# A change to a kernel

A Trainium2 kernel in raw Bass. Each change is traced through the code before it is run; then its result is given, and at the end why.

## The inputs

From the reference program:

~~~python
kernel_name = 'mk_adaln_ffn_d1_seqx_r8_a362b8'
~~~

The reference program's inputs, by name, type and shape:

~~~text
x: float32 [128, 32, 256]
itok_B_0_7: int32 [128]
fside_8xS_0: float32 [8, 32]
L0_cond_weights: float32 [8, 32, 32]
L0_ffn_gate_w: float32 [64, 256]
L0_ffn_w1: float32 [64, 176, 256]
L0_ffn_w2: float32 [64, 256, 176]
L0_ffn_w3: float32 [64, 176, 256]
L0_ffn_sw1: float32 [352, 256]
L0_ffn_sw2: float32 [256, 352]
L0_ffn_sw3: float32 [352, 256]
~~~

## The kernel

This version passes the check below. Parts that the changes do not touch are left out, as marked.

~~~python
import numpy as np
import concourse.bass as bass
from concourse import mybir
from contextlib import ExitStack
F32, I32, BF16, F16 = mybir.dt.float32, mybir.dt.int32, mybir.dt.bfloat16, mybir.dt.float16
F32R = mybir.dt.float32r
ACT, ALU, AX = mybir.ActivationFunctionType, mybir.AluOpType, mybir.AxisListType
B, C, T = 128, 32, 256
NSUB = 8
D = T
E, TOPK, INTER, CAP = 64, 6, 176, 128
SINTER = 2 * INTER
P = 128
N = B * C
NT = N // P
SPT = P // C
KD = D // P
GT = 4
NG = NT // GT
GTOK = GT * P
ROW = D + E
IH = INTER // 2
SCH = [(0, 128), (128, 128), (256, SINTER - 256)]
UNITS = 2 * len(SCH)
HTOK = GTOK // 2
EARLY = 5
NB = NG // 2
YSLOTS = 6
SPG = GTOK // C
SLOTS = 4
BUFS = 3
CW = C + 1
BIG = 3.0e38
GONE = -3.0e38
FLOOR = -87.3
UNCHOSEN = 64 * 128
HALF_N = N // 2
def wait(eng, sem, count):
    if not (isinstance(count, int) and count <= 0):
        eng.wait_ge(sem, count)
def wait_apart(eng, sem, count, passed):
    if not (isinstance(count, int) and count <= 0):
        eng.wait_ge(sem, count)
        eng.sem_inc(passed, 1)
def SLOT_OF(b, par):
    return (2 * b + par) % YSLOTS if isinstance(b, int) else b * -4 + (12 + par)
def build_adaln_moe(nc, x, subj, table, gate_t, w13_t, w2_t, sw13_t, sw2_t, out):
# ... lines 48 to 50 left out
    with ctx:
        def sb(name, shape, dt):
            return ctx.enter_context(nc.sbuf_tensor(name, shape, dt))
        def sem(name):
            return ctx.enter_context(nc.semaphore(name))
        rows_dram = nc.dram_tensor("rows_dram", (N, ROW), F32).ap()
        acc_dram = [nc.dram_tensor(f"acc{a}_dram", (N + CAP, D), F32).ap() for a in range(2)]
# ... lines 58 to 99 left out
        carry = sb("carry", [P, NG + 1, E], BF16)
# ... lines 101 to 137 left out
        ones = sb("ones", [P, P], BF16)
        zeros_h = sb("zeros_h", [P, P], F16)
# ... lines 140 to 148 left out
        bank = [ctx.enter_context(nc.psum_tensor(f"bank{i}", [P, 512], F32)) for i in range(8)]
# ... lines 150 to 156 left out
        cnt_ps = bank[6][:, 0:E]
        tab_ps = bank[7][:, 0:E]
# ... lines 159 to 180 left out
        xe_in = [sem(f"xe_in{i}") for i in range(SLOTS)]
        acc_added = [sem(f"acc_added{i}") for i in range(2)]
        acc_in = [sem(f"acc_in{i}") for i in range(BUFS)]
        block = ctx.enter_context(nc.Block())
        def over_bodies(eng, body):
            body(0)
            body(1)
            with eng.Fori(2, NB) as b:
                body(b)
            body(NB)
        def landed(e, slot):
            if isinstance(e, int):
                return ((e - SLOTS) // 2 + 1) * 16 if e >= SLOTS else 0
            return e * 8 - (SLOTS + slot % 2) * 8 + 16
        LATE = list(range(EARLY, NG))
        ORDER = [0, 1, 5, 2, 6, 7, 3, 4]
        AFTER = [(5, 5), (6, 0), (6, 3), (6, 5), (7, 1), (7, 4), (7, 5), None]
        @block.sync
        def _(sp):
            sp.dma_start(subj_sb[:, :], subj.to_broadcast([P, B])).then_inc(s["subj_in"], 16)
            sp.dma_start(table_sb[:, :, :], table.rearrange("(h p) w -> p h w", p=P)).then_inc(s["table_in"], 16)
            per = zeros.shape[1] // D
            acc_flat = [acc_dram[a][0:N, :].rearrange("(r p n) d -> r p (n d)", p=P, n=per) for a in range(2)]
            def load_group(g):
                sp.dma_start(x_all[:, g * GT:(g + 1) * GT, :], x_rows[:, g * GT:(g + 1) * GT, :]).then_inc(x_in[g % 2], 16)
            def store_scores(b):
                sp.wait_ge(s["score_done"], b + 1)
                sp.dma_start(rows_tiles[:, 2 * b * GT:2 * (b + 1) * GT, D:ROW],
                             scores.rearrange("p a q e -> p (a q) e")).then_inc(s["p_stored"], 16)
            def start_sum(g):
                sp.wait_ge(s["zadd_done"], g * 2 + 2)
                sp.dma_start(acc_tiles[0][:, g * GT:(g + 1) * GT, :], x_all[:, g * GT:(g + 1) * GT, :]).then_inc(s["acc_zero"], 16)
# ... lines 213 to 235 left out
            def load_expert(e, slot):
                wait(sp, s["ey_done"], e - SLOTS + 1)
                sp.dma_start(w13[:, slot, :, :], w13_t[bass.ds(e, 1)].rearrange("a p k n -> p (a k) n")).then_inc(w_in[slot], 16)
                sp.dma_start(w2[:, slot, :, :], w2_t[bass.ds(e, 1)].rearrange("a p k n -> p (a k) n")).then_inc(w_in[slot], 16)
# ... lines 240 to 248 left out
            def load_sums(n):
                g = ORDER[n]
                for a in range(2):
                    sp.dma_start(acc_sb[a][:, n % BUFS, :, :], acc_tiles[a][:, g * GT:(g + 1) * GT, :]).then_inc(acc_in[n % BUFS], 16)
            def store_result(g, tiles):
                i = g * GT + tiles[0]
                sp.dma_start(out_rows[:, i:i + len(tiles), :], x_all[:, i:i + len(tiles), :]).then_inc(s["out_stored"], 16)
# ... lines 256 to 269 left out
            for h in range(2):
                sp.wait_ge(s["zadd_done"], (NG - 1) * 2 + h + 1)
                store_result(NG - 1, range(2 * h, 2 * h + 2))
            sp.wait_ge(s["out_stored"], (NG + 1) * 16)
        @block.gpsimd
        def _(pool):
# ... lines 276 to 296 left out
            nc.gpsimd.iota(iota_c[:, :, :], [[1, P], [0, TOPK]], base=0, channel_multiplier=0,
                           allow_small_or_imprecise_dtypes=True).then_inc(s["consts"], 1)
            def left_of_h(g, u):
                m = SCH[u // 2][1]
                where = (slice(0, m), u // 2, slice((u % 2) * HTOK, (u % 2 + 1) * HTOK))
                pool.wait_ge(s["hThi_done"], g * UNITS + u + 1)
                nc.gpsimd.tensor_tensor(hTlo[where], hf[0:m, u % 2, :], hThi[where].bitcast(F32),
                                        ALU.subtract).then_inc(s["hTlo_done"], 1)
            def carry_of(g):
                pool.wait_ge(s["chosen_done"], g + 1)
                wait(pool, s["carry_done"], g)
                nc.gpsimd.tensor_tensor(pair[:, :, :], chosen[:, g * GT:g * GT + 2, :], chosen[:, g * GT + 2:g * GT + 4, :],
                                        ALU.add).then_inc(s["pair_done"], 1)
                pool.wait_ge(s["pair_done"], g + 1)
                nc.gpsimd.tensor_tensor(gsum[:, :], pair[:, 0, :], pair[:, 1, :], ALU.add).then_inc(s["gsum_done"], 1)
                pool.wait_ge(s["gsum_done"], g + 1)
                nc.gpsimd.tensor_tensor(carry[:, g + 1, :], carry[:, g, :],
                                        gsum[:, :], ALU.add).then_inc(s["carry_done"], 1)
            def scores_of(b):
                pool.wait_ge(s["recip_done"], b + 1)
                wait(pool, s["p_stored"], b * 16)
                nc.gpsimd.tensor_tensor(scores[:, :, :, :], exps[:, :, :, :],
                                        rsum[:, :, :].unsqueeze(3).to_broadcast([P, 2, GT, E]),
                                        ALU.mult).then_inc(s["score_done"], 1)
            def left_of_y(g, slot):
                pool.wait_ge(s["yhi_done"], g + 1)
                for k in range(KD):
                    where = (slice(None), k, slice(slot * GTOK, (slot + 1) * GTOK))
                    last = nc.gpsimd.tensor_tensor(ylo[where].rearrange("p (q c) -> p q c", q=GT), ytr[:, :, k, :],
                                                   yhi[where].bitcast(F32).rearrange("p (q c) -> p q c", q=GT), ALU.subtract)
                last.then_inc(s["ylo_done"], 1)
            for b in range(NB + 1):
                shared, cond = b > 0, b < NB
                if shared:
                    carry_of(b * 2 - 1)
                    left_of_h(b - 1, 0)
                    left_of_h(b - 1, 1)
                    scores_of(b - 1)
                    left_of_h(b - 1, 2)
                if cond:
                    left_of_y(b * 2, (b * 2) % YSLOTS)
                if shared:
                    left_of_h(b - 1, 3)
                    left_of_h(b - 1, 4)
                    left_of_h(b - 1, 5)
                if cond:
                    carry_of(b * 2)
                    left_of_y(b * 2 + 1, (b * 2 + 1) % YSLOTS)
            for par in range(2):
                pool.wait_ge(y_stored[par], NG // 2 * 16)
            pool.wait_ge(s["p_stored"], NB * 16)
            pool.wait_ge(s["idx_done"], 1)
            def gather(e, slot, rounds):
                if rounds is not None:
                    pool.wait_ge(s["xt_done"], e - SLOTS + 1)
                    pool.wait_ge(s["eh_done"], e - SLOTS + 1)
                wait_apart(pool, s["ri_done"], e + 1, s["pool_passed"])
                pool.indirect_dma_start(xe[:, slot, :], None, rows_dram, bass.IndirectOffsetOnAxis(ri[:, slot, 0:1], 0),
                                        bounds_check=N - 1, oob_is_err=False).then_inc(xe_in[slot], 16)
            def scatter(e, slot):
                a = slot % 2
                wait(pool, acc_added[a], (e - slot) // 2 * 16 + slot // 2 * 16 if isinstance(e, int) else e * 8 - a * 8)
                wait_apart(pool, s["wi_done"], e + 1, s["pool_passed"])
                wait_apart(pool, s["eyrow_done"], e + 1, s["pool_passed"])
                pool.indirect_dma_start(acc_dram[a], bass.IndirectOffsetOnAxis(wi[:, slot, 0:1], 0), ey[:, slot, :], None,
                                        bounds_check=N + CAP - 1, oob_is_err=True, compute_op=ALU.add).then_inc(acc_added[a], 16)
            for slot in range(SLOTS):
                gather(slot, slot, None)
            pool.wait_ge(s["acc_zero"], 2 * (NG + 1) * 16)
            for slot in range(SLOTS):
                gather(SLOTS + slot, slot, 1)
# ... lines 368 to 380 left out
        def _(act):
# ... lines 382 to 384 left out
            nc.scalar.copy(sw2hi[0:SCH[2][1], 2, :], sw2[0:SCH[2][1], 2, :]).then_inc(s["swhi_done"], 1)
            def take_rows(g, par, rounds):
                act.wait_ge(s["bias_done"], g + 1)
                wait(act, y_stored[par], rounds * 16)
                for q in range(GT):
                    act.wait_ge(s["y_done"], g * 2 + q // 2 + 1)
                    nc.scalar.activation(yrow[:, par, q, :], y_ps[q // 2][:, q % 2, :], ACT.Identity,
                                         bias=bias[:, par, q:q + 1]).then_inc(s["yrow_done"], 1)
            def take_yT(g):
                wait(act, s["lg_done"], g)
                wait(act, s["ylo_done"], g)
                for h in range(2):
                    act.wait_ge(s["yT_done"], g * 2 + h + 1)
                    nc.scalar.copy(ytr[:, 2 * h:2 * h + 2, :, :], yT_ps[h]).then_inc(s["ytr_done"], 1)
            def round_y(g, slot, b):
                act.wait_ge(s["ytr_done"], g * 2 + 2)
                wait(act, s["unit_done"], b * UNITS - UNITS)
                for k in range(KD):
                    last = nc.scalar.copy(yhi[:, k, bass.ds(slot * GTOK, GTOK)].rearrange("p (q c) -> p q c", q=GT), ytr[:, :, k, :])
                last.then_inc(s["yhi_done"], 1)
            def load_table(function, before):
                wait(act, s["warm_done"], before)
                nc.scalar.activation(warm[:, :], zeros[:, 0:1], function).then_inc(s["warm_done"], 1)
            def exp_of(b):
                act.wait_ge(s["consts"], 1)
                load_table(ACT.Exp, b * 2)
                act.wait_ge(s["key_done"], b * 2 + 2)
                wait(act, s["score_done"], b)
                nc.scalar.activation(exps[:, :, :, :], key[:, :, :, 0:E], ACT.Exp).then_inc(s["exp_done"], 1)
                load_table(ACT.Silu, b * 2 + 1)
            def silu(g, u):
                m = SCH[u // 2][1]
                act.wait_ge(s["unit_done"], g * UNITS + u + 1)
                wait(act, s["hf_done"], g * UNITS + u - 1)
                nc.scalar.activation(sg[0:m, u % 2, :], unit_ps[u % 2][0:m, 0, :], ACT.Silu).then_inc(s["silu_done"], 1)
            def round_h(g, u):
                m = SCH[u // 2][1]
                act.wait_ge(s["hf_done"], g * UNITS + u + 1)
                wait(act, s["z_done"], g * 2)
                nc.scalar.copy(hThi[0:m, u // 2, (u % 2) * HTOK:(u % 2 + 1) * HTOK], hf[0:m, u % 2, :]).then_inc(s["hThi_done"], 1)
            def pay(r, par, tables=None):
                act.wait_ge(s["oneexp_done"], r + 1)
                wait(act, s["tab_done"], r - 1 if tables is None else tables)
                for q in range(GT):
                    last = nc.scalar.activation(payload[:, par, q, :, :], oneexp[:, par, q, :, :], ACT.Copy,
                                                scale=ids[:, bass.ds(r * GT + q, 1)])
                last.then_inc(s["payload_done"], 1)
            def body(b):
                shared, cond = not (isinstance(b, int) and b == 0), not (isinstance(b, int) and b == NB)
                behind = not (isinstance(b, int) and b <= 1)
                if shared:
                    silu(b - 1, 0)
                    round_h(b - 1, 0)
                if cond:
                    take_rows(b * 2, 0, b)
                if shared:
                    silu(b - 1, 1)
                    round_h(b - 1, 1)
                if cond:
                    take_yT(b * 2)
                    round_y(b * 2, SLOT_OF(b, 0), b)
                if behind:
                    pay(b * 2 - 3, 1, b * 2 - 3)
                if shared:
                    silu(b - 1, 2)
                    round_h(b - 1, 2)
                    silu(b - 1, 3)
                if cond:
                    take_rows(b * 2 + 1, 1, b)
                if shared:
                    round_h(b - 1, 3)
                    silu(b - 1, 4)
                    if not cond:
                        pay(b * 2 - 2, 0)
                if cond:
                    take_yT(b * 2 + 1)
                if shared:
                    round_h(b - 1, 4)
                    silu(b - 1, 5)
                if cond:
                    round_y(b * 2 + 1, SLOT_OF(b, 1), b)
                if shared:
                    round_h(b - 1, 5)
                    if cond:
                        pay(b * 2 - 2, 0)
                if cond:
                    exp_of(b)
                else:
                    pay(b * 2 - 1, 1)
            over_bodies(act, body)
            for u in range(UNITS):
                silu(EARLY - 1, u)
                round_h(EARLY - 1, u)
            def take_xT(e, slot):
                act.wait_ge(s["xt_done"], e + 1)
                wait(act, s["h_done"], e - 1)
                nc.scalar.copy(xeT[:, slot % 2, :, :], xeT_ps[slot % 2]).then_inc(s["xeT_done"], 1)
            def take_h(e, slot):
                act.wait_ge(s["h_done"], e + 1)
                wait(act, s["eh_done"], e - 1)
                nc.scalar.activation(eg[:, slot % 2, :], h_ps[slot % 2][:, 0:INTER], ACT.Silu).then_inc(s["eg_done"], 1)
            def take_y(e, slot):
                act.wait_ge(s["ey_done"], e + 1)
                wait(act, acc_added[slot % 2], landed(e, slot))
                nc.scalar.copy(ey[:, slot, :], ey_ps[slot % 2]).then_inc(s["eyrow_done"], 1)
            def steady(e, slot):
                take_xT(e + 1, slot + 1)
                take_h(e, slot)
                take_y(e - 1, (slot - 1) % SLOTS)
# ... lines 494 to 511 left out
        def _(dve):
# ... lines 513 to 519 left out
            nc.vector.memset(subj32[:, B:, :], 0.0)
            nc.vector.tensor_scalar(subj32[:, 0:B, :], subj_sb[:, :].unsqueeze(2).to_broadcast([P, B, 2]), float(C), None, ALU.mult).then_inc(s["subj32_done"], 1)
            dve.wait_ge(s["table_in"], 16)
            nc.vector.tensor_copy(tab3[:, :, 0, :], table_sb[:, :, :]).then_inc(s["tab3_done"], 1)
# ... lines 524 to 531 left out
            nc.vector.tensor_copy(ids[:, :], ids_i[:, :]).then_inc(s["dve_const"], 1)
            def build_blocks(g, par):
                dve.wait_ge(s["selw_done"], g + 1)
                wait(dve, s["yrow_done"], (g - 1) * GT)
                nc.vector.tensor_copy(bias[:, par, :], selw_ps[par][:, :, C]).then_inc(s["bias_done"], 1)
                nc.vector.tensor_tensor(wblk[:, par, :, :].rearrange("p q (j d) -> p q j d", j=SPT),
                                        selw_ps[par][:, :, 0:C].unsqueeze(2).to_broadcast([P, GT, SPT, C]),
                                        blocks[:, :, :].unsqueeze(1).to_broadcast([P, GT, SPT, C]),
                                        ALU.mult).then_inc(s["wblk_done"], 1)
            def select(b):
                wait(dve, s["selw_done"], b * 2)
                for par in range(2):
                    for h in range(2):
                        last = nc.vector.tensor_tensor(
                            sel[:, par, h, :].rearrange("p (s c e) -> p s c e", c=C // 2, e=2),
                            subj32[:, bass.ds(b * (2 * SPG) + par * SPG, SPG), :].unsqueeze(2).to_broadcast([P, SPG, C // 2, 2]),
                            rowdiff[:, h, :].rearrange("p (c e) -> p c e", e=2).unsqueeze(1).to_broadcast([P, SPG, C // 2, 2]),
                            ALU.is_equal)
                    last.then_inc(s["sel_done"], 1)
            def shifted_logits(g, par, b):
                lg = lg_ps
                dve.wait_ge(s["lg_done"], g + 1)
                nc.vector.tensor_reduce(rowmax[:, :], lg, AX.X, ALU.max).then_inc(s["rowmax_done"], 1)
                dve.wait_ge(s["rowmax_done"], g + 1)
                wait(dve, s["exp_done"], b)
                k64 = key[:, par, :, 0:E]
                nc.vector.tensor_tensor(k64, lg, rowmax[:, :].unsqueeze(2).to_broadcast([P, GT, E]),
                                        ALU.subtract).then_inc(s["shift_done"], 1)
                dve.wait_ge(s["shift_done"], g + 1)
                nc.vector.tensor_scalar(k64, k64, FLOOR, None, ALU.max).then_inc(s["key_done"], 1)
            def choose(g, par):
                wait_apart(dve, s["key_done"], g + 1, s["dve_passed"])
                for q in range(GT):
                    last = nc.vector.max(top8[:, q, :], key[:, par, q, :])
                last.then_inc(s["top8_done"], 1)
                wait_apart(dve, s["top8_done"], g + 1, s["dve_passed"])
                for q in range(GT):
                    last = nc.vector.match_replace(left[:, q, :], top8[:, q, :], key[:, par, q, :], GONE)
                last.then_inc(s["left_done"], 1)
                dve.wait_ge(s["left_done"], g + 1)
                mine = chosen[:, bass.ds(g * GT, GT), :]
                nc.vector.tensor_tensor(mine, left[:, :, 0:E], key[:, par, :, 0:E], ALU.is_lt).then_inc(s["chosen_done"], 1)
            def sums_of(b):
                dve.wait_ge(s["exp_done"], b + 1)
                nc.vector.tensor_reduce(esum[:, :, :], exps[:, :, :, :], AX.X, ALU.add).then_inc(s["esum_done"], 1)
                dve.wait_ge(s["esum_done"], b + 1)
                wait(dve, s["score_done"], b)
                nc.vector.reciprocal(rsum[:, :, :], esum[:, :, :]).then_inc(s["recip_done"], 1)
            def slots_of(r):
                dve.wait_ge(s["pos_done"], r + 1)
                nc.vector.tensor_tensor(slot1[:, :, :], pos_ps, slot0[:, :].unsqueeze(1).to_broadcast([P, GT, E]),
                                        ALU.add).then_inc(s["slot1_done"], 1)
                dve.wait_ge(s["slot1_done"], r + 1)
                nc.vector.scalar_tensor_tensor(slotv[:, :, :], pos_ps, float(CAP - UNCHOSEN), slot1[:, :, :],
                                               ALU.is_lt, ALU.mult).then_inc(s["slotv_done"], 1)
            def codes_of(r):
                wait_apart(dve, s["slotv_done"], r + 1, s["dve_passed"])
                for q in range(GT):
                    last = nc.vector.max(s8[:, q, :], slotv[:, q, :])
                last.then_inc(s["s8_done"], 1)
                dve.wait_ge(s["s8_done"], r + 1)
                nc.vector.tensor_scalar(slot_i[:, :, :], s8[:, :, :], -1.0, None, ALU.add).then_inc(s["sloti_done"], 1)
                dve.wait_ge(s["sloti_done"], r + 1)
                nc.vector.tensor_scalar(pos_i[:, :, :], slot_i[:, :, :], CAP - 1, None, ALU.bitwise_and)
                nc.vector.tensor_scalar(exp_i[:, :, :], slot_i[:, :, :], 7, None, ALU.arith_shift_right).then_inc(s["split_done"], 1)
                dve.wait_ge(s["split_done"], r + 1)
                nc.vector.tensor_copy(pos_h[:, :, :], pos_i[:, :, :])
                nc.vector.tensor_copy(exp_h[:, :, :], exp_i[:, :, :]).then_inc(s["code_done"], 1)
            def one_hot_pos(r, par, tables=None):
                dve.wait_ge(s["code_done"], r + 1)
                wait(dve, s["tab_done"], r - 1 if tables is None else tables)
                for q in range(GT):
                    last = nc.vector.tensor_tensor(onepos[:, par, q, :, :], iota_c[:, :, :],
                                            pos_h[:, q, 0:TOPK].unsqueeze(1).to_broadcast([P, P, TOPK]),
                                            ALU.is_equal)
                last.then_inc(s["onepos_done"], 1)
            def one_hot_exp(r, par, payloads=None):
                wait(dve, s["payload_done"], r - 1 if payloads is None else payloads)
                for q in range(GT):
                    last = nc.vector.tensor_tensor(oneexp[:, par, q, :, :], iota_e[:, :, :],
                                                   exp_h[:, q, 0:TOPK].unsqueeze(1).to_broadcast([P, E, TOPK]),
                                                   ALU.is_equal)
                last.then_inc(s["oneexp_done"], 1)
            def gated(g, u):
                m = SCH[u // 2][1]
                dve.wait_ge(s["silu_done"], g * UNITS + u + 1)
                wait(dve, s["hTlo_done"], g * UNITS + u - 1)
                wait(dve, s["hThi_done"], g * UNITS + u - 1)
                nc.vector.tensor_tensor(hf[0:m, u % 2, :], sg[0:m, u % 2, :], unit_ps[u % 2][0:m, 1, :],
                                        ALU.mult).then_inc(s["hf_done"], 1)
            def left_of_h(g, u):
                m = SCH[u // 2][1]
                where = (slice(0, m), u // 2, slice((u % 2) * HTOK, (u % 2 + 1) * HTOK))
                dve.wait_ge(s["hThi_done"], g * UNITS + u + 1)
                nc.vector.tensor_tensor(hTlo[where], hf[0:m, u % 2, :], hThi[where].bitcast(F32),
                                        ALU.subtract).then_inc(s["hTlo_done"], 1)
            def add_shared(g):
                for h in range(2):
                    dve.wait_ge(s["z_done"], g * 2 + h + 1)
                    xh = x_all[:, bass.ds(g * GT + 2 * h, 2), :]
                    nc.vector.tensor_tensor(xh, xh, z_ps[h], ALU.add).then_inc(s["zadd_done"], 1)
            dve.wait_ge(s["subj32_done"], 1)
            select(0)
            dve.wait_ge(s["swhi_done"], 1)
            m2 = SCH[2][1]
            nc.vector.tensor_tensor(sw13lo[:, :, :], sw13[:, :, :], sw13hi[:, :, :].bitcast(F32), ALU.subtract)
            nc.vector.tensor_tensor(sw2lo[:, 0:2, :], sw2[:, 0:2, :], sw2hi[:, 0:2, :].bitcast(F32), ALU.subtract)
            nc.vector.tensor_tensor(sw2lo[0:m2, 2, :], sw2[0:m2, 2, :], sw2hi[0:m2, 2, :].bitcast(F32),
                                    ALU.subtract).then_inc(s["swlo_done"], 1)
            def body(b):
                shared, cond = not (isinstance(b, int) and b == 0), not (isinstance(b, int) and b == NB)
                behind = not (isinstance(b, int) and b <= 1)
                first, second = b * 2, b * 2 + 1
                if cond:
                    build_blocks(first, 0)
                    build_blocks(second, 1)
                if shared:
                    choose(second - 2, 1)
                    gated(b - 1, 0)
                if behind:
                    one_hot_pos(first - 3, 1, first - 3)
                    one_hot_exp(first - 3, 1, first - 3)
                if shared:
                    sums_of(b - 1)
                    gated(b - 1, 1)
                    slots_of(first - 2)
                    codes_of(first - 2)
                    gated(b - 1, 2)
                if cond:
                    shifted_logits(first, 0, b)
                if shared:
                    one_hot_pos(first - 2, 0)
                    gated(b - 1, 3)
                    one_hot_exp(first - 2, 0)
                    slots_of(second - 2)
                    gated(b - 1, 4)
                    codes_of(second - 2)
                    gated(b - 1, 5)
                if cond:
                    choose(first, 0)
                if cond:
                    select(b + 1)
                    shifted_logits(second, 1, b)
                else:
                    one_hot_pos(second - 2, 1)
                    one_hot_exp(second - 2, 1)
                if shared:
                    add_shared(b - 1)
            def read_index(e, slot, rounds):
                wait(dve, xe_in[slot], rounds * 16)
                nc.vector.tensor_copy(ri[:, slot, :], idx_read[:, bass.ds(e, 1)]).then_inc(s["ri_done"], 1)
            def write_index(e, slot):
                wait(dve, acc_added[slot % 2], landed(e, slot))
                nc.vector.tensor_copy(wi[:, slot, :], idx_write[:, bass.ds(e, 1)]).then_inc(s["wi_done"], 1)
            def indices():
                dve.wait_ge(s["tab_final"], 1)
                nc.vector.tensor_scalar(idxf[:, :], tab_ps, float(HALF_N), None, ALU.add).then_inc(s["idxf_done"], 1)
                nc.vector.tensor_scalar(empty[:, :], cnt_ps, iota_p[:, 0:1], dump_p[:, 0:1], ALU.is_le, ALU.mult).then_inc(s["empty_done"], 1)
                dve.wait_ge(s["idxf_done"], 1)
                nc.vector.tensor_copy(idx_read[:, :], idxf[:, :])
                dve.wait_ge(s["empty_done"], 1)
                nc.vector.tensor_tensor(idx_write[:, :], empty[:, :], idxf[:, :], ALU.add).then_inc(s["idx_done"], 1)
                dve.wait_ge(s["idx_done"], 1)
            over_bodies(dve, body)
            for u in range(UNITS):
                gated(EARLY - 1, u)
                left_of_h(EARLY - 1, u)
                if u == 1:
                    indices()
                    for e in range(SLOTS):
                        read_index(e, e, 0)
                    write_index(0, 0)
            add_shared(EARLY - 1)
            def score_h(e, slot):
                dve.wait_ge(s["eg_done"], e + 1)
                wait(dve, s["eht_done"], e - 1)
                nc.vector.scalar_tensor_tensor(eh[:, slot % 2, :], eg[:, slot % 2, :], xe[:, slot, bass.ds(e + D, 1)],
                                               h_ps[slot % 2][:, INTER:2 * INTER], ALU.mult, ALU.mult).then_inc(s["eh_done"], 1)
            def take_hT(e, slot):
                dve.wait_ge(s["eht_done"], e + 1)
                wait(dve, s["ey_done"], e - 1)
                nc.vector.tensor_copy(ehT[0:IH, slot % 2, :, :], ehT_ps[slot % 2]).then_inc(s["ehT_done"], 1)
            def steady(e, slot, rounds, more=True):
                take_hT(e - 1, (slot - 1) % SLOTS)
                write_index(e, slot)
# ... lines 717 to 730 left out
            def combine(n):
                g = ORDER[n]
                mine = x_all[:, g * GT:(g + 1) * GT, :]
                first, second = acc_sb[0][:, n % BUFS, :, :], acc_sb[1][:, n % BUFS, :, :]
                if g < EARLY:
                    dve.wait_ge(acc_in[n % BUFS], (n // BUFS + 1) * 32)
                    nc.vector.tensor_tensor(mine, first, second, ALU.add).then_inc(s["combined"], 1)
                else:
                    dve.wait_ge(s["sum_done"], sum(i in LATE for i in ORDER[:n + 1]))
                    if AFTER[n][0] > g:
                        dve.wait_ge(s["zadd_done"], g * 2 + 2)
                    nc.vector.tensor_tensor(mine, mine, first, ALU.add).then_inc(s["combined"], 1)
            for g in LATE:
                for u in range(UNITS):
                    gated(g, u)
                    left_of_h(g, u)
                    for n, after in enumerate(AFTER):
                        if after == (g, u):
                            combine(n)
                if AFTER[ORDER.index(g)][0] == g:
                    dve.wait_ge(s["combined"], ORDER.index(g) + 1)
                add_shared(g)
            combine(NG - 1)
        @block.tensor
        def _(pe):
            mm = nc.tensor.matmul
            pe.wait_ge(s["consts"], 1)
            mm(tab_ps, zeros_h[:, :], zeros_h[:, 0:E], start=True, stop=False)
            def select_weights(g, par):
                pe.wait_ge(s["sel_done"], g + 1)
                wait(pe, s["ytr_done"], (g - par) * 2)
                for q in range(GT):
                    for h in range(2):
                        for part in range(3):
                            last = mm(selw_ps[par][:, q, :], sel[:, par, h, q * P:(q + 1) * P], tab3[:, h, part, :],
                                      start=(h + part == 0), stop=(h + part == 3))
                last.then_inc(s["selw_done"], 1)
            def rows(g, par, rounds):
                pe.wait_ge(s["wblk_done"], g + 1)
                pe.wait_ge(x_in[par], (rounds + 1) * 16)
                for h in range(2):
                    wait(pe, s["yrow_done"], g * GT + 2 * h - 2)
                    if par == 0:
                        wait(pe, s["zadd_done"], rounds * 2 + h - 3)
                    for q in range(2 * h, 2 * h + 2):
                        last = mm(y_ps[h][:, q % 2, :], wblk[:, par, q, :],
                                  x_all[:, bass.ds(g * GT + q, 1), :].rearrange("p a n -> p (a n)"), start=True, stop=True)
                    last.then_inc(s["y_done"], 1)
            def turn_rows(g, par):
                if par == 0:
                    pe.wait_ge(s["wblk_done"], g + 2)
                for h in range(2):
                    pe.wait_ge(s["yrow_done"], g * GT + 2 * h + 2)
                    wait(pe, s["ytr_done"], g * 2 + h - 1)
                    for q in range(2):
                        for k in range(KD):
                            last = nc.tensor.transpose(yT_ps[h][:, q, k, :], yrow[:, par, 2 * h + q, k * P:(k + 1) * P], ident[:, :])
                    last.then_inc(s["yT_done"], 1)
            def logits(g, par):
                wait(pe, s["shift_done"], g)
                wait(pe, s["slotv_done"], g - 1)
                for q in range(GT):
                    pe.wait_ge(s["ytr_done"], g * 2 + q // 2 + 1)
                    for k in range(KD):
                        last = mm(lg_ps[:, q, :], ytr[:, q, k, :], gate_sb[:, k, :], start=(k == 0), stop=(k == KD - 1))
                last.then_inc(s["lg_done"], 1)
            def positions(r, par):
                pe.wait_ge(s["carry_done"], r + 1)
                if isinstance(r, int) and r == NG - 1:
                    pe.wait_ge(s["slotv_done"], r)
                else:
                    wait(pe, s["shift_done"], r + 2)
                grp = chosen[:, bass.ds(r * GT, GT), :]
                ps = pos_ps
                mm(ps, earlier[:, :], grp, start=True, stop=False)
                mm(ps, mark[:, :], grp, start=False, stop=False)
                for q in range(GT - 1):
                    mm(ps[:, q + 1:GT, :], ones[:, :], chosen[:, bass.ds(r * GT + q, 1), :].to_broadcast([P, GT - 1 - q, E]),
                       start=False, stop=False)
                mm(ps, ones[:, :], carry[:, bass.ds(r, 1), :].to_broadcast([P, GT, E]), start=False, stop=True).then_inc(s["pos_done"], 1)
            def table_of(r, par):
                pe.wait_ge(s["onepos_done"], r + 1)
                pe.wait_ge(s["payload_done"], r + 1)
                for q in range(GT):
                    for k in range(TOPK):
                        last = mm(tab_ps, onepos[:, par, q, :, k], payload[:, par, q, :, k], start=False, stop=False)
                last.then_inc(s["tab_done"], 1)
            def unit(g, u, slot):
                lo, m = SCH[u // 2]
                pe.wait_ge(s["ylo_done"], g + 1)
                wait(pe, s["hf_done"], g * UNITS + u - 1)
                for w in range(2):
                    cols = slice(w * SINTER + lo, w * SINTER + lo + m)
                    n = 0
                    for k in range(KD):
                        for wt, y in ((sw13hi, yhi), (sw13hi, ylo), (sw13lo, yhi)):
                            last = mm(unit_ps[u % 2][0:m, w, :], wt[:, k, cols], y[:, k, bass.ds(slot * GTOK + (u % 2) * HTOK, HTOK)],
                                      start=(n == 0), stop=(n == 3 * KD - 1))
                            n += 1
                last.then_inc(s["unit_done"], 1)
            def down(g, before):
                for h in range(2):
                    wait(pe, s["zadd_done"], g * 2 + h - 1)
                    if before is not None:
                        wait(pe, s["yrow_done"], before * GT + 2 * h + 2)
                    pe.wait_ge(s["hTlo_done"], g * UNITS + (UNITS - 1) + h)
                    for q in range(2):
                        tok = (2 * h + q) * P
                        n = 0
                        for c, (lo, m) in enumerate(SCH):
                            for ht, wt in ((hThi, sw2hi), (hThi, sw2lo), (hTlo, sw2hi)):
                                last = mm(z_ps[h][:, q, :], ht[0:m, c, tok:tok + P], wt[0:m, c, :],
                                          start=(n == 0), stop=(n == 3 * len(SCH) - 1))
                                n += 1
                    last.then_inc(s["z_done"], 1)
            pe.wait_ge(s["tab3_done"], 3)
            pe.wait_ge(s["gate_in"], 16)
            def body(b):
                shared, cond = not (isinstance(b, int) and b == 0), not (isinstance(b, int) and b == NB)
                behind = not (isinstance(b, int) and b <= 1)
                first, second = b * 2, b * 2 + 1
                def fill(u):
                    if shared:
                        unit(b - 1, u, b - 1)
                if cond:
                    select_weights(first, 0)
                    select_weights(second, 1)
                fill(0)
                if cond:
                    rows(first, 0, b)
                fill(1)
                if shared:
                    positions(first - 2, 0)
                if cond:
                    turn_rows(first, 0)
                fill(2)
                if cond:
                    logits(first, 0)
                    rows(second, 1, b)
                if behind:
                    table_of(first - 3, 1)
                fill(3)
                if shared:
                    positions(second - 2, 1)
                fill(4)
                if cond:
                    turn_rows(second, 1)
                fill(5)
                if cond:
                    logits(second, 1)
                if shared:
                    down(b - 1, second if cond else None)
                    table_of(first - 2, 0)
            body(0)
            pe.wait_ge(s["swlo_done"], 1)
            body(1)
            with pe.Fori(2, NB) as b:
                body(b)
            body(NB)
            for u in range(UNITS):
                if u == 2:
                    table_of(NG - 1, 1)
                    mm(tab_ps, zeros_h[:, :], zeros_h[:, 0:E], start=False, stop=True)
                    mm(cnt_ps, ones[:, :], carry[:, NG, :], start=True, stop=True).then_inc(s["tab_final"], 1)
                unit(EARLY - 1, u, (EARLY - 1) % YSLOTS)
            down(EARLY - 1, None)
            def x_turn(e, slot):
                wait(pe, s["xeT_done"], e - 1)
                for k in range(KD):
                    last = nc.tensor.transpose(xeT_ps[slot % 2][:, k, :], xe[:, slot, k * P:(k + 1) * P], ident[:, :])
                last.then_inc(s["xt_done"], 1)
            def up(e, slot):
                pe.wait_ge(s["xeT_done"], e + 1)
                wait(pe, s["eh_done"], e - 1)
                for k in range(KD):
# ... lines 906 to 913 left out
            def down_e(e, slot):
                pe.wait_ge(s["ehT_done"], e + 1)
                wait(pe, s["eyrow_done"], e - 1)
                for k in range(2):
                    last = mm(ey_ps[slot % 2], ehT[0:IH, slot % 2, k, :], w2[:, slot, k, :], start=(k == 0), stop=(k == 1))
                last.then_inc(s["ey_done"], 1)
            def steady(e, slot, rounds, rounds_next):
# ... lines 921 to 925 left out
                down_e(e - 1, (slot - 1) % SLOTS)
            pe.wait_ge(s["hTlo_done"], EARLY * UNITS)
            pe.wait_ge(s["zadd_done"], EARLY * 2)
            pe.wait_ge(s["idx_done"], 1)
            for e in range(2):
# ... lines 931 to 942 left out
            e = E - 1
            h_turn(e - 1, (e - 1) % SLOTS)
            pe.wait_ge(w_in[e % SLOTS], E // SLOTS * 32)
            up(e, e % SLOTS)
            down_e(e - 1, (e - 1) % SLOTS)
            h_turn(e, e % SLOTS)
            down_e(e, e % SLOTS)
            pe.wait_ge(s["eh_done"], E)
            pe.wait_ge(s["ehT_done"], E)
            for g in LATE:
                for u in range(UNITS):
                    unit(g, u, g % YSLOTS)
                down(g, None)
def kernel(x, itok_B_0_7, fside_8xS_0, L0_cond_weights, L0_ffn_gate_w, L0_ffn_w1, L0_ffn_w2, L0_ffn_w3,
           L0_ffn_sw1, L0_ffn_sw2, L0_ffn_sw3):
    import concourse.bacc as bacc
    from concourse.bass_utils import run_bass_kernel_spmd
    w1, w3, w2 = np.asarray(L0_ffn_w1), np.asarray(L0_ffn_w3), np.asarray(L0_ffn_w2)
    up = np.concatenate([w1, w3], axis=1)
    lay = {
        "x": np.asarray(x),
        "subj": np.asarray(itok_B_0_7).reshape(1, B),
        "table": np.concatenate([np.asarray(L0_cond_weights), np.asarray(fside_8xS_0)[:, :, None]], axis=2).reshape(NSUB * C, CW),
        "gate_t": np.asarray(L0_ffn_gate_w).T.reshape(KD, P, E).transpose(1, 0, 2),
        "w13_t": up.transpose(0, 2, 1).reshape(E, KD, P, 2 * INTER).transpose(0, 2, 1, 3),
        "w2_t": w2.transpose(0, 2, 1).reshape(E, 2, IH, D).transpose(0, 2, 1, 3),
        "sw13_t": np.concatenate([np.asarray(L0_ffn_sw1), np.asarray(L0_ffn_sw3)], axis=0).T.reshape(KD, P, 2 * SINTER).transpose(1, 0, 2),
        "sw2_t": np.asarray(L0_ffn_sw2).T,
    }
    nc = bacc.Bacc("TRN2", target_bir_lowering=False, num_devices=1)
    arrays, aps = {}, {}
    for name, a in lay.items():
        a = np.ascontiguousarray(a)
        arrays[name] = a
        aps[name] = nc.dram_tensor(name, a.shape, mybir.dt.from_np(a.dtype), kind="ExternalInput").ap()
    aps["out"] = nc.dram_tensor("out", (B, C, T), F32, kind="ExternalOutput").ap()
    build_adaln_moe(nc, **aps)
    r = run_bass_kernel_spmd(nc, [arrays], core_ids=[0])
    return r.results[0]["out"]
~~~

## The check

Each version is built for the chip and then run in the instruction-level simulator with its race detector on. The run must end, and the outputs must be finite and agree with the reference within bounds. A version can fail by a data race, a semaphore race, a deadlock, NaN or inf, wrong values, a read of memory that it has not written, or a refusal by the build. The simulator fills memory that was never written with NaN and refuses most reads of bytes that still belong to an earlier tile.

## Change 1, to the kernel above

~~~diff
--- before.py
+++ after.py
@@ -187,14 +187,14 @@
             body(1)
             with eng.Fori(2, NB) as b:
                 body(b)
-            body(NB)
         def landed(e, slot):
             if isinstance(e, int):
                 return ((e - SLOTS) // 2 + 1) * 16 if e >= SLOTS else 0
             return e * 8 - (SLOTS + slot % 2) * 8 + 16
         LATE = list(range(EARLY, NG))
+        PAYS = {(NB - 1, 4): NG - 3, (NB, 0): NG - 2, (NB, 2): NG - 1}
         ORDER = [0, 1, 5, 2, 6, 7, 3, 4]
-        AFTER = [(5, 5), (6, 0), (6, 3), (6, 5), (7, 1), (7, 4), (7, 5), None]
+        AFTER = [(5, 5), (6, 1), (6, 3), (6, 5), (7, 1), (7, 4), (7, 5), None]
         @block.sync
         def _(sp):
             sp.dma_start(subj_sb[:, :], subj.to_broadcast([P, B])).then_inc(s["subj_in"], 16)
@@ -331,7 +331,9 @@
                     carry_of(b * 2 - 1)
                     left_of_h(b - 1, 0)
                     left_of_h(b - 1, 1)
+                if shared and cond:
                     scores_of(b - 1)
+                if shared:
                     left_of_h(b - 1, 2)
                 if cond:
                     left_of_y(b * 2, (b * 2) % YSLOTS)
@@ -342,6 +344,9 @@
                 if cond:
                     carry_of(b * 2)
                     left_of_y(b * 2 + 1, (b * 2 + 1) % YSLOTS)
+            scores_of(NB - 1)
+            for u in range(UNITS):
+                left_of_h(NB, u)
             for par in range(2):
                 pool.wait_ge(y_stored[par], NG // 2 * 16)
             pool.wait_ge(s["p_stored"], NB * 16)
@@ -430,51 +435,44 @@
                                                 scale=ids[:, bass.ds(r * GT + q, 1)])
                 last.then_inc(s["payload_done"], 1)
             def body(b):
-                shared, cond = not (isinstance(b, int) and b == 0), not (isinstance(b, int) and b == NB)
+                shared = not (isinstance(b, int) and b == 0)
                 behind = not (isinstance(b, int) and b <= 1)
                 if shared:
                     silu(b - 1, 0)
                     round_h(b - 1, 0)
-                if cond:
-                    take_rows(b * 2, 0, b)
+                take_rows(b * 2, 0, b)
                 if shared:
                     silu(b - 1, 1)
                     round_h(b - 1, 1)
-                if cond:
-                    take_yT(b * 2)
-                    round_y(b * 2, SLOT_OF(b, 0), b)
+                take_yT(b * 2)
+                round_y(b * 2, SLOT_OF(b, 0), b)
                 if behind:
                     pay(b * 2 - 3, 1, b * 2 - 3)
                 if shared:
                     silu(b - 1, 2)
                     round_h(b - 1, 2)
                     silu(b - 1, 3)
-                if cond:
-                    take_rows(b * 2 + 1, 1, b)
+                take_rows(b * 2 + 1, 1, b)
                 if shared:
                     round_h(b - 1, 3)
                     silu(b - 1, 4)
-                    if not cond:
-                        pay(b * 2 - 2, 0)
-                if cond:
-                    take_yT(b * 2 + 1)
+                take_yT(b * 2 + 1)
                 if shared:
                     round_h(b - 1, 4)
                     silu(b - 1, 5)
-                if cond:
-                    round_y(b * 2 + 1, SLOT_OF(b, 1), b)
+                round_y(b * 2 + 1, SLOT_OF(b, 1), b)
                 if shared:
                     round_h(b - 1, 5)
-                    if cond:
-                        pay(b * 2 - 2, 0)
-                if cond:
-                    exp_of(b)
-                else:
-                    pay(b * 2 - 1, 1)
+                    pay(b * 2 - 2, 0)
+                exp_of(b)
             over_bodies(act, body)
-            for u in range(UNITS):
-                silu(EARLY - 1, u)
-                round_h(EARLY - 1, u)
+            for g in (NB - 1, NB):
+                for u in range(UNITS):
+                    silu(g, u)
+                    if (g, u) in PAYS:
+                        r = PAYS[g, u]
+                        pay(r, r % 2)
+                    round_h(g, u)
             def take_xT(e, slot):
                 act.wait_ge(s["xt_done"], e + 1)
                 wait(act, s["h_done"], e - 1)
@@ -639,12 +637,11 @@
             nc.vector.tensor_tensor(sw2lo[0:m2, 2, :], sw2[0:m2, 2, :], sw2hi[0:m2, 2, :].bitcast(F32),
                                     ALU.subtract).then_inc(s["swlo_done"], 1)
             def body(b):
-                shared, cond = not (isinstance(b, int) and b == 0), not (isinstance(b, int) and b == NB)
+                shared = not (isinstance(b, int) and b == 0)
                 behind = not (isinstance(b, int) and b <= 1)
                 first, second = b * 2, b * 2 + 1
-                if cond:
-                    build_blocks(first, 0)
-                    build_blocks(second, 1)
+                build_blocks(first, 0)
+                build_blocks(second, 1)
                 if shared:
                     choose(second - 2, 1)
                     gated(b - 1, 0)
@@ -657,8 +654,7 @@
                     slots_of(first - 2)
                     codes_of(first - 2)
                     gated(b - 1, 2)
-                if cond:
-                    shifted_logits(first, 0, b)
+                shifted_logits(first, 0, b)
                 if shared:
                     one_hot_pos(first - 2, 0)
                     gated(b - 1, 3)
@@ -667,14 +663,9 @@
                     gated(b - 1, 4)
                     codes_of(second - 2)
                     gated(b - 1, 5)
-                if cond:
-                    choose(first, 0)
-                if cond:
-                    select(b + 1)
-                    shifted_logits(second, 1, b)
-                else:
-                    one_hot_pos(second - 2, 1)
-                    one_hot_exp(second - 2, 1)
+                choose(first, 0)
+                select(b + 1)
+                shifted_logits(second, 1, b)
                 if shared:
                     add_shared(b - 1)
             def read_index(e, slot, rounds):
@@ -693,15 +684,37 @@
                 nc.vector.tensor_tensor(idx_write[:, :], empty[:, :], idxf[:, :], ALU.add).then_inc(s["idx_done"], 1)
                 dve.wait_ge(s["idx_done"], 1)
             over_bodies(dve, body)
-            for u in range(UNITS):
-                gated(EARLY - 1, u)
-                left_of_h(EARLY - 1, u)
-                if u == 1:
-                    indices()
-                    for e in range(SLOTS):
-                        read_index(e, e, 0)
-                    write_index(0, 0)
-            add_shared(EARLY - 1)
+            g = NB - 1
+            choose(NG - 1, 1)
+            gated(g, 0)
+            one_hot_pos(NG - 3, 1)
+            gated(g, 1)
+            one_hot_exp(NG - 3, 1)
+            slots_of(NG - 2)
+            gated(g, 2)
+            codes_of(NG - 2)
+            gated(g, 3)
+            one_hot_pos(NG - 2, 0)
+            gated(g, 4)
+            one_hot_exp(NG - 2, 0)
+            slots_of(NG - 1)
+            gated(g, 5)
+            codes_of(NG - 1)
+            sums_of(NB - 1)
+            g = NB
+            gated(g, 0)
+            one_hot_pos(NG - 1, 1)
+            add_shared(g - 1)
+            one_hot_exp(NG - 1, 1)
+            for u in range(1, 4):
+                gated(g, u)
+            indices()
+            for e in range(SLOTS):
+                read_index(e, e, 0)
+            write_index(0, 0)
+            for u in range(4, UNITS):
+                gated(g, u)
+            add_shared(g)
             def score_h(e, slot):
                 dve.wait_ge(s["eg_done"], e + 1)
                 wait(dve, s["eht_done"], e - 1)
@@ -740,16 +753,22 @@
                     if AFTER[n][0] > g:
                         dve.wait_ge(s["zadd_done"], g * 2 + 2)
                     nc.vector.tensor_tensor(mine, mine, first, ALU.add).then_inc(s["combined"], 1)
+            gated(EARLY, 0)
+            left_of_h(EARLY, 0)
             for g in LATE:
-                for u in range(UNITS):
+                for u in range(1, UNITS):
                     gated(g, u)
                     left_of_h(g, u)
                     for n, after in enumerate(AFTER):
                         if after == (g, u):
                             combine(n)
+                if g + 1 < NG:
+                    gated(g + 1, 0)
                 if AFTER[ORDER.index(g)][0] == g:
                     dve.wait_ge(s["combined"], ORDER.index(g) + 1)
                 add_shared(g)
+                if g + 1 < NG:
+                    left_of_h(g + 1, 0)
             combine(NG - 1)
         @block.tensor
         def _(pe):
@@ -846,54 +865,63 @@
             pe.wait_ge(s["tab3_done"], 3)
             pe.wait_ge(s["gate_in"], 16)
             def body(b):
-                shared, cond = not (isinstance(b, int) and b == 0), not (isinstance(b, int) and b == NB)
+                shared = not (isinstance(b, int) and b == 0)
                 behind = not (isinstance(b, int) and b <= 1)
                 first, second = b * 2, b * 2 + 1
                 def fill(u):
                     if shared:
                         unit(b - 1, u, b - 1)
-                if cond:
-                    select_weights(first, 0)
-                    select_weights(second, 1)
+                select_weights(first, 0)
+                select_weights(second, 1)
                 fill(0)
-                if cond:
-                    rows(first, 0, b)
+                rows(first, 0, b)
                 fill(1)
                 if shared:
                     positions(first - 2, 0)
-                if cond:
-                    turn_rows(first, 0)
+                turn_rows(first, 0)
                 fill(2)
-                if cond:
-                    logits(first, 0)
-                    rows(second, 1, b)
+                logits(first, 0)
+                rows(second, 1, b)
                 if behind:
                     table_of(first - 3, 1)
                 fill(3)
                 if shared:
                     positions(second - 2, 1)
                 fill(4)
-                if cond:
-                    turn_rows(second, 1)
+                turn_rows(second, 1)
                 fill(5)
-                if cond:
-                    logits(second, 1)
-                if shared:
-                    down(b - 1, second if cond else None)
+                logits(second, 1)
+                if shared:
+                    down(b - 1, second)
                     table_of(first - 2, 0)
             body(0)
             pe.wait_ge(s["swlo_done"], 1)
             body(1)
             with pe.Fori(2, NB) as b:
                 body(b)
-            body(NB)
-            for u in range(UNITS):
-                if u == 2:
-                    table_of(NG - 1, 1)
-                    mm(tab_ps, zeros_h[:, :], zeros_h[:, 0:E], start=False, stop=True)
-                    mm(cnt_ps, ones[:, :], carry[:, NG, :], start=True, stop=True).then_inc(s["tab_final"], 1)
-                unit(EARLY - 1, u, (EARLY - 1) % YSLOTS)
-            down(EARLY - 1, None)
+            g = NB - 1
+            unit(g, 0, g)
+            positions(NG - 2, 0)
+            unit(g, 1, g)
+            unit(g, 2, g)
+            unit(g, 3, g)
+            positions(NG - 1, 1)
+            unit(g, 4, g)
+            unit(g, 5, g)
+            unit(g + 1, 0, g + 1)
+            table_of(NG - 3, 1)
+            down(g, None)
+            g = NB
+            unit(g, 1, g)
+            unit(g, 2, g)
+            table_of(NG - 2, 0)
+            unit(g, 3, g)
+            table_of(NG - 1, 1)
+            mm(tab_ps, zeros_h[:, :], zeros_h[:, 0:E], start=False, stop=True)
+            mm(cnt_ps, ones[:, :], carry[:, NG, :], start=True, stop=True).then_inc(s["tab_final"], 1)
+            unit(g, 4, g)
+            unit(g, 5, g)
+            down(g, None)
             def x_turn(e, slot):
                 wait(pe, s["xeT_done"], e - 1)
                 for k in range(KD):
@@ -949,9 +977,12 @@
             down_e(e, e % SLOTS)
             pe.wait_ge(s["eh_done"], E)
             pe.wait_ge(s["ehT_done"], E)
+            unit(EARLY, 0, EARLY % YSLOTS)
             for g in LATE:
-                for u in range(UNITS):
+                for u in range(1, UNITS):
                     unit(g, u, g % YSLOTS)
+                if g + 1 < NG:
+                    unit(g + 1, 0, (g + 1) % YSLOTS)
                 down(g, None)
 def kernel(x, itok_B_0_7, fside_8xS_0, L0_cond_weights, L0_ffn_gate_w, L0_ffn_w1, L0_ffn_w2, L0_ffn_w3,
            L0_ffn_sw1, L0_ffn_sw2, L0_ffn_sw3):
~~~

### Trace

1. The diff, in order.
- `over_bodies` loses `body(NB)`; it serves act and dve (perhaps sp in left-out lines). `PAYS` is new; `AFTER[1]` moves from (6,0) to (6,1).
- Pool: `scores_of(NB-1)` moves from inside trip NB to after the loop, and six `left_of_h(NB, u)` are added there.
- Act: body loses `cond`; the tail runs silu/round_h for groups 3 and 4 with `pay` by `PAYS`.
- DVE: body loses `cond`; the tail is rewritten for groups 3 and 4, and group 4's `left_of_h` leaves DVE. In LATE, `gated(g+1,0)` goes before `add_shared(g)` and `left_of_h(g+1,0)` after it.
- PE: body loses `cond`; the tail is written out, with unit(4,0) before down(3), and in LATE unit(g+1,0) before down(g).

2. Constants. N=4096, NT=32, NG=8, NB=4, EARLY=5, UNITS=6, YSLOTS=6. Bodies are 0, 1, then Fori 2..3, so groups 0,1,2 of the shared FFN are done in bodies 1..3. The tail handles g=3 (old body(4)) and g=4 (old EARLY loop). LATE is 5,6,7. In the tail, `unit(g,u,g)` uses slots 3 and 4, matching g % 6.

3. Does another engine rely on `over_bodies` for body(NB)? Act and dve call it in printed lines. SP's lines 213 to 235 and 256 to 269 are left out; SP has `load_group`, `store_scores`, `start_sum`. If SP called it with body(NB), the change would drop work there; those lines are unprinted and nothing follows from them. The printed `store_scores(b)` waits score_done b+1, which still reaches 4.

4. Pool order against DVE. Old body 4: carry_of(7), left_of_h(3,0..1), scores_of(3), left_of_h(3,2..5). New trip b=4: carry_of(7), left_of_h(3,0..5), then scores_of(3), then left_of_h(4,0..5). carry_of(7) needs chosen_done 8, from `choose(NG-1,1)`, first in the DVE tail. left_of_h(3,u) needs hThi_done 18+u+1. scores_of(3) needs recip_done 4, which `sums_of(3)` supplies after gated(3,5). Does DVE before sums_of need scores_of(3)? sums_of(3) waits exp_done 4 (act body 3 ended with exp_of(3)) and score_done 3. No cycle there.
DVE gated(4,0) waits hTlo_done 24-1=23 and hThi_done 23: Pool left_of_h(3,4), available. gated(4,1) waits 24; gated(4,2) waits hTlo 25, i.e. left_of_h(4,0), after scores_of(3), which needs recip_done 4 and p_stored 48. Fine.

5. hTlo_done increments: Pool reaches 30 through group 4, then DVE increments for group 5. Can two engines' increments mix? DVE's left_of_h(5,0) follows gated(5,0), which waits hTlo_done 29 and hThi 29. DVE's left_of_h(5,0) waits hThi_done 31, from act round_h(5,0), presumably in the unprinted act late lines. Before that DVE ran `add_shared(4)`, waiting z_done 10; down(4) waits hTlo_done 4*6+5+h = 30 for h=1. So all Pool increments (30) precede z_done 10 and DVE's later increment. Ordered.

6. hf, sg and hThi reuse. gated writes hf[u%2] after waiting on hTlo and hThi counts g*6+u-1, that is two units back finished. For LATE, gated(6,0) waits hTlo_done 35: left_of_h(5,4) is done. left_of_h(6,0) writes hTlo[:,0,0:HTOK] while down(5) reads hTlo: it follows add_shared(5), which waits z_done 12, both halves. That closes hTlo.
hThi: round_h(6,0) waits z_done 12 (`wait(act, s["z_done"], g*2)`). Closes too.
Group 4: Pool left_of_h(4,0) waits hThi_done 25, and round_h(4,0) waits z_done 8, so down(3) is finished. Closes by the same chain.

7. Deadlock in the tail between PE and act: unit(4,0) on PE waits ylo_done 5 and hf_done 23 (gated(3,4)). table_of(5,1) waits onepos_done 6, payload_done 6. payload 6 comes from act pay(5) at (3,4), after silu(3,4). silu(3,4) waits unit_done 23, hf_done 21. unit(3,4) on PE comes before. pay(5) waits oneexp_done 6 and tab_done 4: `pay(r, r%2)` gives r-1=4; tab_done counts table_of(0..4): table_of(0) is in body 1 (first-2=0), table_of(1) in body 2, table_of(2) body 2, table_of(3) body 3, table_of(4) body 3. So 5 by the tail. oneexp_done 6: DVE one_hot_exp(5) after gated(3,1). gated(3,1) needs silu(3,1), before pay on act. Good.
payload count before: bodies do pay(0) in body 1, pay(1) and pay(2) in 2, pay(3), pay(4) in 3. So pay(5) is sixth; correct order.
one_hot_exp(5) waits payload_done 4, one_hot_pos(5) waits tab_done 4. Good.

8. DVE tail one by one. slots_of(6) waits pos_done 7. positions(6) on PE follows unit(3,0), waits carry_done 6 at r=6 → r+1=7. carry_done counts: carry_of(0) in trip 0, ... carry_of(6) at trip 3, giving 7. shift_done r+2 = 8: shifted_logits(7) in body 3. Good. choose(6,0) ran in body 3.
codes_of(6) after gated(3,2). one_hot_pos(6) waits tab_done 5, fine. But between one_hot_pos(5)/one_hot_exp(5) and codes_of(6) which overwrites pos_h/exp_h: both are same-engine earlier reads; oneexp 5 issues before slots_of(6) with waits on the chain between. DVE's own waits handle write-after-read here: codes_of waits slotv_done, sloti, split, each later DVE completions.
one_hot_exp(6) waits payload_done 5: fine. slots_of(7) waits pos_done 8; positions(7) waits carry_done 8 and slotv_done 7 (r==NG-1). carry_done 8 needs Pool carry_of(7) after chosen_done 8. Fine.

9. Does PE positions(7), after unit(3,3), block anything DVE needs first? unit(3,3) waits hf_done 20 (gated(3,1)). positions(7) needs slotv 7 from slots_of(6), which precedes gated(3,2). slots_of(6) needs pos 7 only. unit(3,4) waits hf_done 21 = gated(3,2), after slots_of(6). DVE gated(3,3) needs silu(3,3), unit_done 22, already earlier than positions(7). No cycle. slots_of(7) after gated(3,4), one_hot_exp(6): gated(3,4) needs silu(3,4) from unit(3,4), after positions(7), which waits carry_done 8 and slots_of(6). Good.

10. act at (4,0): silu(4,0), pay(6), round_h(4,0). pay(6) waits oneexp_done 7 (DVE after gated(3,4)) and tab_done 5. silu(4,0) waits unit_done 25. Then round_h(4,0) waits hf_done 25 and z_done 8. z_done 8 needs down(3): zadd_done 3*2+h-1 = 5 or 6 (add_shared(2) in body 3), hTlo 23, 24. Before it table_of(5). All met.
DVE: gated(4,0), one_hot_pos(7) waits tab_done 6 (table_of(5) precedes down(3)): met. add_shared(3) waits z_done 8. one_hot_exp(7) waits payload_done 6: met. gated(4,1) needs silu(4,1) after round_h(4,0); unit(4,1) waits hf_done 24. Fine. pay(7) at (4,2) waits oneexp_done 8 and tab_done 6: DVE supplies oneexp before gated(4,1). table_of(6) after unit(4,2): onepos 7, payload 7. table_of(7) after unit(4,3): payload 8 comes after silu(4,2), needing unit(4,2). unit(4,3) waits hf_done 26 = gated(4,1). Good. gated(4,2) needs silu(4,2), issued before pay(7). gated(4,3) needs hTlo 26: Pool left_of_h(4,1). Fine. indices waits tab_final: after table_of(7). Good.

11. z_ps and y_ps share banks, and so do pos_ps and lg_ps, per left-out lines 150 to 156, which limits the proof. Known: cnt_ps in bank 6, tab_ps in bank 7. positions waits shift_done r+2 or slotv, so lg_ps and pos_ps appear to share. If cnt_ps shares bank 6 with lg/pos, cnt's start would need slots_of(7) done; table_of(7) waits onepos_done 8, which follows codes_of(7). Closed.
down waits yrow_done, so z_ps shares with y_ps; down(3, None) drops the `before` wait. For g=3 the previous rows(7) were read by act to yrow_done 32; unit(3,0) and following do not wait yrow, but down(3) waits hTlo 23, reached through act after body 3. Closed; old body(NB) also passed None.
Does unit(g+1,0) before down(g) share a bank with z_ps or be read still? unit_ps[0] reuse: unit(4,0) waits hf_done 23, gated(3,4), the last reader of unit_ps[0]; silu(3,4) precedes it. Closed.

12. unit(5,0) now precedes LATE: yhi slots 5, 0, 1 were written by round_y(5), (6), (7): slot 6%6=0, 7%6=1. Body 3: SLOT_OF(3,0) = 12-12=0, unit_done wait 3*6-6=12, group 0 and 1 read. Ok. Same as before.
unit(6,0) before down(5): waits hf_done 35 = gated(5,4). DVE gated(6,0) precedes add_shared(5), needing silu(6,0) on act. Act's LATE loop is left out (494 to 511) and not changed: presumably silu, round_h in order. round_h(5,5) precedes silu(6,0), which waits unit_done 37, hf_done 35: no dependence on z. Then round_h(6,0) waits hf_done 37, z_done 12. down(5) waits hTlo 35,36 by DVE left_of_h(5,5), before gated(6,0). No cycle.

13. combine placement. AFTER (6,1): the loop now starts at u=1, so (6,0) would never fire; (6,1) does. n=1, g=1 <EARLY: waits acc_in. SP's store waits combined counts. (5,5) combine(0); (6,1) 1; (6,3) n=2 is g=5: waits zadd_done 12, add_shared(5) done after g=5. (6,5) n=3, g=2; (7,1) n=4 g=6: AFTER>6 false for 7? AFTER[4][0]=7>6, waits zadd 14, done. (7,4) g=7 is n=5 with ORDER[5]=7: AFTER[5][0]=7==g, so combined 6 is waited before add_shared(7). All eight fire once in order. SP ends on zadd 15, 16.
gated(7,0) before add_shared(6) adds no touch of x_all.

14. scores: exps is written at exp_of; last scores_of(3) waits p_stored 48. SP's store_scores(3) comes at an unprinted point, needing score_done 4, which needs Pool past left_of_h(3,5). If SP holds weights loads behind it nothing in the tail's PE chain needs them. Expert gathers follow p_stored 64. Pool's left_of_h(4,u) before the y_stored waits: once scores_of(3) has run, these need PE/act/DVE only. But DVE's write_index(0,0)/read_index do not wait on Pool gathers at rounds 0. gather needs ri_done. No cycle.

15. Fori semaphores and the pool-side operands: left_of_h on gpsimd uses SBUF hf, hThi, hTlo only, all legal. The removal of hTlo from DVE for g=4: PE waits hTlo_done 30 before experts; Pool delivers. DVE's wait on Pool completions for hf reuse uses counts; Pool is the single in-order incrementer, but do hTlo_done Pool completions order? Same pattern as groups 0..3, and the counts are by instruction completion on one in-order queue.
add_shared(3) on x_all against store/start_sum: start_sum waits zadd 2g+2, unchanged.

16. Weighing. Every moved wait has its count met earlier in each queue, and the single transfer of hTlo_done from Pool to DVE is ordered through z_done 10. The riskiest new access is left_of_h(4,u) on Pool into hTlo while down(3) may read; round_h's `wait(act, s["z_done"], g * 2)` closes it. The remaining doubt is the unprinted SP and act lines. The expectation is that the version ends with correct values.

Verdict before the run: it passes the check (chance of passing: 80 in 100).

### Result

The version passed the check.

## Why change 1 passed

A near version deadlocked:

~~~text
DeadlockException: Deadlock detected!
simulate(): machine quiescent with 29 timeline(s) still parked — deadlock:
  core 0 I-1011: parked on SemWait { wait: SyncWait { sync_type: semaphore, id: 122, ant_name: Some("hf_done"), wait_mode: sem_ge_imm, wait_value: Some(23), wait_reg: None }, receive_overhead_ns: 4 }
  core 0 I-113: parked on SemWait { wait: SyncWait { sync_type: semaphore, id: 143, ant_name: Some("score_done"), wait_mode: sem_ge_imm, wait_value: Some(4), wait_reg: None }, receive_overhead_ns: 0 }
[cut]
~~~

From that version to this one:

~~~diff
--- before.py
+++ after.py
@@ -332,5 +332,7 @@
                     left_of_h(b - 1, 0)
                     left_of_h(b - 1, 1)
+                if shared and cond:
                     scores_of(b - 1)
+                if shared:
                     left_of_h(b - 1, 2)
                 if cond:
@@ -343,4 +345,5 @@
                     carry_of(b * 2)
                     left_of_y(b * 2 + 1, (b * 2 + 1) % YSLOTS)
+            scores_of(NB - 1)
             for u in range(UNITS):
                 left_of_h(NB, u)
~~~

The change could most easily have broken at the Pool queue's place for `scores_of(3)`. The DVE tail now calls `sums_of(NB - 1)` only after `gated(3,5)`, so `recip_done` 4 comes late. Each `gated(g,u)` of groups 3 and 4 waits on `hTlo_done` g*6+u-1, which Pool raises in its own program order.

In the near version `scores_of(3)` stood between `left_of_h(3,1)` and `left_of_h(3,2)`. Pool stopped there with `hTlo_done` at 20. `gated(3,4)` needs 21, from `left_of_h(3,2)`, so `hf_done` stopped at 22 and `sums_of(3)` was never reached. The message agrees: a wait on `hf_done` 23, likely `round_h(3,4)` on act or `unit(4,0)` on PE, and a wait on `score_done` 4, likely `store_scores(3)` on SP.

Here `if shared and cond:` skips it in trip 4, and `scores_of(NB - 1)` follows `left_of_h(3,5)`. Pool thus brings `hTlo_done` to 22 first, `gated(3,5)` runs, and `sums_of(3)` releases Pool. The next need for later Pool work is `gated(4,2)`, at 25, which DVE issues after `sums_of(3)`.

In the earlier kernel `sums_of(b - 1)` preceded `gated(b - 1, 1)`, which protected the old Pool place. The rule comes from the code's counts and each engine's program order.

On a chip. No chip run of this version is shown, and a pass in the simulator leaves that open.

The trace in hindsight. The forecast was right. Step 4 decided it: "scores_of(3) needs recip_done 4, which `sums_of(3)` supplies after gated(3,5)", and Pool now runs all six `left_of_h(3,u)` first.

Steps 3, 11, 12 and 14 rested partly on left-out lines: SP's loops, the PSUM views, act's late loop, and where SP issues `store_scores(3)`. The pass settles these doubts for the simulator run, which ended without a reported race, deadlock or wrong value.

To carry over. When a peeled tail moves a producer later in one engine's queue, list what its consumer on the other in-order queue holds back behind it, and check that the producer's predecessors need none of it; where they need some, moving the consumer later too is a cure, as here.
